# A change to a kernel

A Trainium2 kernel in raw Bass. Each change is traced through the code before it is run; then its result is given, and at the end why.

## The inputs

From the reference program:

~~~python
kernel_name = 'mk_decoder_postln_d2_seqx_r2_0e640f'
~~~

The reference program's inputs, by name, type and shape:

~~~text
x: float32 [8, 100, 512]
ctx_1024: float32 [8, 722, 512]
L0_attn_Wq: float32 [512, 512]
L0_attn_bq: float32 [512]
L0_attn_Wk: float32 [512, 512]
L0_attn_bk: float32 [512]
L0_attn_Wv: float32 [512, 512]
L0_attn_bv: float32 [512]
L0_attn_Wo: float32 [512, 512]
L0_attn_bo: float32 [512]
L0_xattn_WQ: float32 [512, 512]
L0_xattn_WK: float32 [512, 512]
L0_xattn_WV: float32 [512, 512]
L0_ffn_gate_w: float32 [512, 8]
L0_ffn_gate_b: float32 [8]
L0_ffn_w1: float32 [8, 512, 512]
L0_ffn_b1: float32 [8, 512]
L0_ffn_w2: float32 [8, 512, 512]
L0_ffn_b2: float32 [8, 512]
L0_ffn_w3: float32 [8, 512, 512]
L0_ffn_b3: float32 [8, 512]
L1_attn_Wq: float32 [512, 512]
L1_attn_Wk: float32 [512, 512]
L1_attn_Wv: float32 [512, 512]
L1_attn_Wo: float32 [512, 512]
L1_attn_W_down_kv: float32 [512, 128]
L1_attn_W_up_k: float32 [128, 512]
L1_attn_W_up_v: float32 [128, 512]
L1_xattn_Wq: float32 [1024, 512]
L1_xattn_bq: float32 [1024]
L1_xattn_Wk: float32 [1024, 512]
L1_xattn_bk: float32 [1024]
L1_xattn_Wv: float32 [1024, 512]
L1_xattn_bv: float32 [1024]
L1_xattn_Wo: float32 [512, 1024]
L1_xattn_bo: float32 [512]
L1_ffn_kernel: bfloat16 [512, 512]
L1_ffn_input_scale: float32 [1]
L1_ffn_kernel_scale: float32 [1]
L1_ffn_bias: bfloat16 [512]
~~~

## The kernel

This version passes the check below. Parts that the changes do not touch are left out, as marked.

~~~python
from contextlib import ExitStack
import numpy as np
import concourse.bass as bass
from concourse import mybir
ALU = mybir.AluOpType
ACT = mybir.ActivationFunctionType
AX = mybir.AxisListType
F32 = mybir.dt.float32
FR = mybir.dt.float32r
BF16 = mybir.dt.bfloat16
I32 = mybir.dt.int32
U32 = mybir.dt.uint32
P = 128
B, T, D = 8, 100, 512
S = 722
NH, HD = 16, 32
C = D // P
# ... lines 18 to 20 left out
KT = -(-S // P)
LAST = S - (KT - 1) * P
# ... lines 23 to 79 left out
def program(nc, g, out):
    ctx = ExitStack()
    with ctx:
# ... lines 83 to 89 left out
        def sem(name):
            held.append(nc.alloc_semaphore(name=name))
            return held[-1]
# ... lines 93 to 112 left out
        def product_stage(name, jobs, banks=8, first=0, ready=None, sync=None, vector=None):
            filled, hi_done, lo_done = sem(name + "_filled"), sem(name + "_hi"), sem(name + "_lo")
# ... lines 115 to 184 left out
        def split_stage(name, items):
            hi_done, lo_done = sem(name + "_hi"), sem(name + "_lo")
# ... lines 187 to 197 left out
        def landed_first(landed, job):
            emit = job[0]
            def late(pe, view):
                nc.tensor.wait_ge(*landed)
                return emit(pe, view)
            return (late,) + job[1:]
        def fold_stage(name, chunks, a_rows, b_rows, dst, b_pair=None, extras=(), extra_jobs=()):
            where = ExitStack()
            RAW = 3
# ... lines 207 to 209 left out
            landed = [sem(f"{name}_landed{i}") for i in range(RAW)]
            hi_done, lo_done, through, out_hi, out_lo, extra_s = (sem(f"{name}_{s}") for s in (
                "hi", "lo", "through", "out_hi", "out_lo", "extra"))
            both = 1 if b_pair is not None else 2
            with nc.Block() as block:
                @block.sync
                def _(sp):
                    for k in range(chunks):
                        if k >= RAW:
                            sp.wait_ge(through, k - RAW + 1)
                        sp.dma_start(ra[:, k % RAW, :], a_rows(k)).then_inc(landed[k % RAW], 16)
                        if b_pair is None:
                            sp.dma_start(rb[:, k % RAW, :], b_rows(k)).then_inc(landed[k % RAW], 16)
                @block.scalar
                def _(act):
                    for k in range(chunks):
                        s = k % RAW
                        act.wait_ge(landed[s], 16 * both * (k // RAW + 1))
# ... lines 228 to 275 left out
        def issue_stage(name, groups):
            landed = [nc.alloc_semaphore(name=f"{name}{i}") for i in range(len(groups))]
            with nc.Block() as block:
                @block.sync
                def _(sp):
                    for s, loads in zip(landed, groups):
                        for dst, src in loads:
                            sp.dma_start(dst, src).then_inc(s, 16)
            return [(s, 16 * len(loads)) for s, loads in zip(landed, groups)]
        def await_stage(landed):
            with nc.Block() as block:
                @block.sync
                def _(sp):
                    sp.wait_ge(*landed)
        def norm_stage(name, emit, residual, gain=None, turned=True, z=None, plain=None, sync=None,
                       scalar=None, vector=None, side=()):
            made, added, stat, aggr = (sem(f"{name}_{s}") for s in ("made", "added", "stat", "aggr"))
            rooted, normed, turned_s, hi_done, lo_done, side_made, side_hi, side_lo = (
                sem(f"{name}_{s}") for s in ("rooted", "normed", "turned", "hi", "lo", "side", "side_hi", "side_lo"))
# ... lines 295 to 434 left out
        started, cleared = sem("started"), nc.alloc_semaphore(name="rows_cleared")
        rows_dram = nc.dram_tensor("expert_rows", [SPARE + P, XW], F32).ap()
# ... lines 437 to 507 left out
        def attention_stage(name, q, k, v, yT, masked, decay, phase, rows_landed=None, plus=None, sync=None, share_at=None):
# ... lines 509 to 514 left out
            sc = [sem(f"{name}_scores{r}") for r in range(HPC)]
            (clip, faded, red, sub, ex, tp, kept, pv, summed, rc, spread, shared, yn, residual) = (
                sem(f"{name}_{s}") for s in (
# ... lines 518 to 538 left out
            with nc.Block() as block:
# ... lines 540 to 542 left out
                def _(pe):
# ... lines 544 to 559 left out
                    def turn(b, rs):
                        for r in rs:
                            key = ("w", b, r)
                            pe.wait_ge(ex, unit(b, r))
                            ring_free(pe, key)
                            for c in range(C):
                                mm = nc.tensor.transpose(bank(key)[0:T, c * T:(c + 1) * T],
                                                         E_[:, b % 2, r, c, :], ident[0:T, 0:T])
                            mm.then_inc(tp, 1)
# ... lines 569 to 594 left out
                    for b in range(B):
                        for rs in HALVES:
                            if b + 1 < B:
                                scores(b + 1, rs)
                            turn(b, rs)
# ... lines 600 to 667 left out
                def _(act):
# ... lines 669 to 680 left out
                    def keep(key):
                        kind, b, r = key
                        act.wait_ge(tp, at[key] + 1)
                        rows_ = T if kind == "w" else P
                        if kind == "w" and b >= 2 and r == 0:
                            act.wait_ge(summed, b - 1)
                        if kind == "s" and b >= 2:
                            act.wait_ge(yn, b - 1)
                        to = aT[:, b % 2, r, :, :] if kind == "w" else share[:, b % 2, :, :]
                        nc.scalar.activation(to, bank(key)[0:rows_, :].rearrange("p (c t) -> p c t", c=C),
                                             ACT.Identity).then_inc(kept, 1)
                    expo(0, range(HPC))
                    for b in range(B):
                        for rs in HALVES:
                            for r in rs:
                                keep(("w", b, r))
                            if rs is HALVES[-1] and b >= 1:
                                keep(("s", b - 1, 0))
                            if b + 1 < B:
                                expo(b + 1, rs)
                    keep(("s", B - 1, 0))
# ... lines 702 to 713 left out
        def rope_stage():
            made, biased, swapped, t1s, t2s, added = (sem("rope_" + s) for s in (
# ... lines 716 to 718 left out
            masked = sem("mask")
# ... lines 720 to 756 left out
                        nc.gpsimd.tensor_tensor(by_batch(t1[:, n % 2, :]), by_batch(f[:, n % 4, :]),
                                                table(cos_q if jobs[n][3] else cos), ALU.mult).then_inc(t1s, 1)
                @block.sync
                def _(sp):
                    sp.dma_start(bo_rows[:], g["L0_attn_bo"].partition_broadcast(P)).then_inc(bo0_landed, 16)
                @block.vector
                def _(dve):
                    nc.vector.tensor_copy(causal[:], causal_f.unsqueeze(1).to_broadcast([T, C, T])).then_inc(masked, 1)
                    for n, (w, m, h, q) in enumerate(jobs):
                        dve.wait_ge(swapped, n + 1)
                        if n >= 2:
                            dve.wait_ge(added, n - 1)
                        nc.vector.tensor_tensor(by_batch(t2[:, n % 2, :]), by_batch(ps[:, 4 + n % 4, 0:HALF]),
                                                table(sin_q if q else sin), ALU.mult).then_inc(t2s, 1)
                        dve.wait_ge(t2s, n + 1)
                        dve.wait_ge(t1s, n + 1)
                        to = (qf if q else kf)[:, m, h * HALF:(h + 1) * HALF]
                        nc.vector.tensor_tensor(to, t1[:, n % 2, :], t2[:, n % 2, :], ALU.add).then_inc(added, 1)
        rope_stage()
        wst.close()
        att = ExitStack()
        RAWS = 5
        own_raws = [shelf[:, i] for i in range(3)]
        lent_raws = [sb_at(f"ctx_lent{i}", [P, KT, D], xT_at + 4 * C * N * i) for i in range(2)]
        raws = own_raws + lent_raws
        ctx_landed = [[nc.alloc_semaphore(name=f"ctx{l}_landed{i}") for i in range(RAWS)] for l in range(2)]
        def load_context(sp, layer, b):
            whole = (KT - 1) * P
            landed = ctx_landed[layer][b % RAWS]
            sp.dma_start(raws[b % RAWS][:, 0:KT - 1, :],
                         g["ctx_1024"][b, 0:whole, :].rearrange("(j p) d -> p j d", p=P)).then_inc(landed, 16)
            sp.dma_start(raws[b % RAWS][0:LAST, KT - 1, :],
                         g["ctx_1024"][b, whole:S, :]).then_inc(landed, 16)
        def context_ahead(layer, rows):
            def load(sp):
                for b in range(rows):
                    load_context(sp, layer, b)
            return load
        attention_stage("att0", qf, kf, v, yT, True, None, att, bo0_landed, plus=bv_out[:], sync=context_ahead(0, 3))
        att.close()
        lnd = ExitStack()
        raw_q, raw_k, raw_v = (sb(f"x0_raw_{n}", [P, C, D], F32, lnd) for n in "qkv")
        in_fold = [(nc.alloc_semaphore(name=f"in_fold_{n}"), 16) for n in "vqk"]
        def fold_ahead(sp):
            for to, key, landed in ((raw_v, "WV", in_fold[0]), (raw_q, "WQ", in_fold[1]), (raw_k, "WK", in_fold[2])):
                sp.dma_start(to[:], natural(g["L0_xattn_" + key])).then_inc(landed[0], 16)
        norm_stage("norm0", lambda pe, bank, b: emit_products(pe, bank, [
            (yT[:, k, b * T:(b + 1) * T], wo[:, k, :]) for k in range(C)]), x, sync=fold_ahead)
        wv0 = sb_at("x0_wv", [P, C, D], wv_at)
        m0 = Pair(sb_at("x0_m_hi", [P, C, D], wv_at + 4 * C * D, FR), sb_at("x0_m_lo", [P, C, D], xf_at, FR))
        qT = sb_at("x0_qT", [P, C, N], qk_at)
        jobs = [landed_first(in_fold[0], j) if n == 0 else j for n, j in enumerate(turn_weight(raw_v, wv0))]
        for m in range(C):
            job = tile_job([(raw_q[:, k, m * P:(m + 1) * P], raw_k[:, k, :]) for k in range(C)], m0[:, m, :], cols=D)
            if m == 0:
                job = landed_first(in_fold[1], landed_first(in_fold[2], job))
            jobs.append(job)
        product_stage("m0", jobs + project(m0, xT, qT), ready={2 * C: 2 * C})
        lnd.close()
        ph.close()
        free_semaphores()
        def float8_steps(dst, v_, m_):
            return [
                lambda: nc.vector.tensor_scalar(m_.bitcast(I32), v_.bitcast(I32), 0x7F800000, None, ALU.bitwise_and),
                lambda: nc.vector.tensor_scalar(m_, m_, 2.0 ** -6, 1.5 * 2.0 ** 20, ALU.max, ALU.mult),
                lambda: nc.vector.tensor_tensor(v_, v_, m_, ALU.add),
                lambda: nc.vector.tensor_tensor(v_, v_, m_, ALU.subtract),
                lambda: nc.vector.tensor_scalar(m_.bitcast(I32), v_.bitcast(I32), 0x7FFFFFFF, None, ALU.bitwise_and),
                lambda: nc.vector.tensor_scalar(m_, m_, 448.0, 3e38, ALU.is_gt, ALU.mult),
                lambda: nc.vector.scalar_tensor_tensor(dst, m_, 3e38, v_, ALU.mult, ALU.add)]
        RING = 3
# ... lines 828 to 833 stand in the diff
            pn = sb(name + "_pn", [T, 2, S], F32, phase)
            pT = sb(name + "_pT", [P, 2, KT, T], F32, phase)
            st = sb(name + "_st", [T, 2, 4], F32, phase)
            landed = ctx_landed[0]
            (turned, ct_act, ct_dve, scored, peak, less, ex, root, even, turned_p, kept_p, used, a_kept) = (
# ... lines 839 to 844 stand in the diff
            scores_of = lambda: ps[0:T, SB:SB + 2, :].rearrange("q i k -> q (i k)")[:, 0:S]
            def tile_of(b, j):
                return ps[:, (KT * b + j) % RING, :].rearrange("p (c k) -> p c k", c=C)[:, :, 0:keys(j)]
# ... lines 848 to 857 stand in the diff
                        for j in js if b < B else ():
                            n = KT * b + j
                            if j == 0:
                                pe.wait_ge(landed[b % RAWS], 32 * (b // RAWS + 1))
                            if n >= RING:
                                tile_kept(pe, (n - RING) // KT, (n - RING) % KT)
                            for c in range(C):
                                mm = nc.tensor.transpose(ps[:, n % RING, c * P:c * P + keys(j)],
                                                         raw[b % RAWS][0:keys(j), j, c * P:(c + 1) * P],
                                                         ident[0:keys(j), 0:keys(j)])
                            mm.then_inc(turned, 1)
                    def scores(b):
                        tile_kept(pe, b, KT - 2)
                        tile_kept(pe, b, KT - 1)
                        if b >= 1:
                            pe.wait_ge(ex, b)
                        for k0, w in ((0, 512), (512, S - 512)):
                            mm = emit_products(nc.tensor, ps[0:T, SB + k0 // 512, 0:w], [
                                (qT[:, k, b * T:(b + 1) * T], ct[b % 2][:, k, k0:k0 + w]) for k in range(C)])
                        mm.then_inc(scored, 1)
                    def turn_p(b):
                        pe.wait_ge(even, b + 1)
                        if b >= 1:
                            pe.wait_ge(kept_p, 2 * b)
                        for i, rows_, j0, j1 in PARTS:
                            for j in range(j0, j1):
                                mm = nc.tensor.transpose(ps[0:rows_, 5 + i, (j - j0) * T:(j - j0 + 1) * T],
                                                         pn[:, b % 2, j * P:j * P + rows_], ident[0:T, 0:T])
                            mm.then_inc(turned_p, 1)
                    def value(b, c):
                        if c == 0:
                            pe.wait_ge(kept_p, 2 * (b + 1))
                            if b >= 1:
                                pe.wait_ge(a_kept, b)
                        for j in range(KT):
                            mm = nc.tensor.matmul(ps[:, VB, c * T:(c + 1) * T],
                                                  raw[b % RAWS][0:keys(j), j, c * P:(c + 1) * P],
                                                  pT[0:keys(j), b % 2, j, :], start=j == 0, stop=j == KT - 1,
                                                  skip_group_check=True)
                        if c == C - 1:
                            mm.then_inc(used, 1)
                    turn(0, range(KT))
                    scores(0)
                    turn(1, range(KT))
                    turn_p(0)
                    for b in range(B):
                        if b + 1 < B:
                            scores(b + 1)
                        turn(b + 2, (0, 1))
                        value(b, 0)
                        turn(b + 2, (2, 3))
                        value(b, 1)
                        turn(b + 2, (4, 5))
                        value(b, 2)
                        value(b, 3)
                        if b + 1 < B:
                            turn_p(b + 1)
                @block.scalar
                def _(act):
                    def high(b, js):
                        for j in js if b < B else ():
                            if j in BY_DVE:
                                continue
# ... lines 921 to 926 stand in the diff
                        act.wait_ge(less, b + 1)
                        if b >= 2:
                            act.wait_ge(turned_p, 2 * (b - 1))
                            act.wait_ge(root, b - 1)
                        nc.scalar.activation(pn[:, b % 2, :], scores_of(), ACT.Exp, bias=st[:, b % 2, 1:2], scale=scale,
                                             accum_out=st[:, b % 2, 2:3]).then_inc(ex, 1)
                    def keep_p(b):
                        if b >= 2:
                            act.wait_ge(used, b - 1)
                        for i, rows_, j0, j1 in PARTS:
                            act.wait_ge(turned_p, 2 * b + i + 1)
                            nc.scalar.activation(pT[0:rows_, b % 2, j0:j1, :], ps[0:rows_, 5 + i, 0:(j1 - j0) * T].rearrange(
                                "p (j t) -> p j t", t=T), ACT.Identity).then_inc(kept_p, 1)
                    high(0, range(KT))
                    high(1, (0, 1))
                    expo(0)
                    high(1, range(2, KT))
                    keep_p(0)
                    for b in range(B):
                        high(b + 2, (0, 1))
                        if b + 1 < B:
                            expo(b + 1)
                        high(b + 2, range(2, KT))
                        if b + 1 < B:
                            keep_p(b + 1)
                @block.vector
                def _(dve):
                    def low(b, js):
                        for j in js if b < B else ():
                            if j not in BY_DVE:
                                continue
# ... lines 958 to 963 stand in the diff
                        dve.wait_ge(scored, b + 1)
                        nc.vector.tensor_reduce(st[:, b % 2, 0:1], scores_of(), AX.X, ALU.max).then_inc(peak, 1)
                        dve.wait_ge(peak, b + 1)
                        nc.vector.tensor_scalar(st[:, b % 2, 1:2], st[:, b % 2, 0:1], -scale, None,
                                                ALU.mult).then_inc(less, 1)
                    def share(b):
                        dve.wait_ge(ex, b + 1)
                        nc.vector.reciprocal(st[:, b % 2, 3:4], st[:, b % 2, 2:3]).then_inc(root, 1)
                        dve.wait_ge(root, b + 1)
                        nc.vector.tensor_scalar(pn[:, b % 2, :], pn[:, b % 2, :], st[:, b % 2, 3:4], None,
                                                ALU.mult).then_inc(even, 1)
                    def keep_a(b):
                        dve.wait_ge(used, b + 1)
                        nc.vector.tensor_copy(aT_out[:, :, b * T:(b + 1) * T],
                                              ps[:, VB, 0:C * T].rearrange("p (c t) -> p c t", c=C)).then_inc(a_kept, 1)
                    low(0, range(KT))
                    peaks(0)
                    low(1, (0, 1))
                    share(0)
                    low(1, range(2, KT))
                    for b in range(B):
                        if b + 1 < B:
                            peaks(b + 1)
                        low(b + 2, (0, 1))
                        if b + 1 < B:
                            share(b + 1)
                        low(b + 2, range(2, KT))
                        keep_a(b)
        def context_columns(name, qT, aT_out, scale, phase, rowsum, qbk, rows_landed, beside):
            raw = raws
            ct = [sb(f"{name}_ct{i}", [P, C, S], F32, phase) for i in range(2)]
            pk = sb(name + "_pk", [P, 2, KT, T], F32, phase)
            pT = sb(name + "_pT", [P, 2, KT, T], F32, phase)
            one = sb(name + "_one", [P, 1], F32, phase)
            st = sb(name + "_st", [P, 2, 3, KT], F32, phase)
            landed = ctx_landed[1]
            (zeroed, turned, ct_act, ct_dve, scored, shifted, peak, less, ex, sums, root, even, used, summed, counted,
             a_kept, residual) = (sem(f"{name}_{s}") for s in (
                 "zeroed", "turned", "ct_act", "ct_dve", "scored", "shifted", "peak", "less", "exp", "sums", "root", "even",
# ... lines 1003 to 1008 stand in the diff
                return ps[:, (KT * b + j) % RING, :].rearrange("p (c k) -> p c k", c=C)[:, :, 0:keys(j)]
            with nc.Block() as block:
                @block.sync
                def _(sp):
                    for b in range(2, B):
# ... lines 1014 to 1023 stand in the diff
                            if n >= RING:
                                tile_kept(pe, (n - RING) // KT, (n - RING) % KT)
                            for c in range(C):
                                mm = nc.tensor.transpose(ps[:, n % RING, c * P:c * P + keys(j)],
                                                         raw[b % RAWS][0:keys(j), j, c * P:(c + 1) * P],
                                                         ident[0:keys(j), 0:keys(j)])
                            mm.then_inc(turned, 1)
# ... lines 1031 to 1039 stand in the diff
                                                          start=k == 0, stop=k == C - 1, skip_group_check=True)
                            mm.then_inc(scored, 1)
                    def value(b, c):
                        if c == 0:
                            pe.wait_ge(even, b + 1)
                            if b >= 1:
                                pe.wait_ge(a_kept, b)
                        for j in range(KT):
                            mm = nc.tensor.matmul(ps[:, VB, c * T:(c + 1) * T],
                                                  raw[b % RAWS][0:keys(j), j, c * P:(c + 1) * P],
                                                  pT[0:keys(j), b % 2, j, :], start=j == 0, stop=j == KT - 1,
                                                  skip_group_check=True)
                        if c == C - 1:
                            mm.then_inc(used, 1)
                            if b >= 1:
                                pe.wait_ge(counted, b)
                            for j in range(KT):
                                mm = nc.tensor.matmul(ps[0:T, 5, 0:1], pT[0:keys(j), b % 2, j, :], one[0:keys(j), :],
                                                      start=j == 0, stop=j == KT - 1, skip_group_check=True)
                            mm.then_inc(summed, 1)
                    turn(0, range(KT))
                    scores(0)
                    turn(1, range(KT))
# ... lines 1063 to 1084 stand in the diff
                        act.wait_ge(less, b + 1)
                        for j in range(KT):
                            ins = nc.scalar.activation(pk[:, b % 2, j, :], pk[:, b % 2, j, :], ACT.Exp,
                                                       bias=st[:, b % 2, 1, j:j + 1], scale=scale)
                        ins.then_inc(ex, 1)
                    def keep_a(b):
                        act.wait_ge(used, b + 1)
                        nc.scalar.activation(aT_out[:, :, b * T:(b + 1) * T],
                                             ps[:, VB, 0:C * T].rearrange("p (c t) -> p c t", c=C),
                                             ACT.Identity).then_inc(a_kept, 1)
                    keep(0, range(KT))
# ... lines 1096 to 1105 stand in the diff
                    add_bias(rows_landed, residual)
# ... lines 1107 to 1118 stand in the diff
                        for i, rows_, j0, j1 in PARTS:
                            dve.wait_ge(scored, 2 * b + i + 1)
                            if b >= 2 and i == 0:
                                dve.wait_ge(even, b - 1)
                            nc.vector.tensor_tensor(
                                pk[0:rows_, b % 2, j0:j1, :],
                                ps[0:rows_, SB + i, 0:(j1 - j0) * T].rearrange("p (j t) -> p j t", t=T),
                                qbk[0:rows_, b * T:(b + 1) * T].unsqueeze(1).to_broadcast([rows_, j1 - j0, T]),
                                ALU.add).then_inc(shifted, 1)
                        dve.wait_ge(shifted, 2 * (b + 1))
                        nc.vector.tensor_reduce(st[:, b % 2, 0, :], pk[:, b % 2], AX.X, ALU.max).then_inc(peak, 1)
                        dve.wait_ge(peak, b + 1)
                        nc.vector.tensor_scalar(st[:, b % 2, 1, :], st[:, b % 2, 0, :], -scale, None,
                                                ALU.mult).then_inc(less, 1)
                    def share(b):
                        dve.wait_ge(ex, b + 1)
                        if b >= 2:
                            dve.wait_ge(summed, b - 1)
                        nc.vector.tensor_reduce(st[:, b % 2, 0, :], pk[:, b % 2], AX.X, ALU.add).then_inc(sums, 1)
                        dve.wait_ge(sums, b + 1)
                        nc.vector.reciprocal(st[:, b % 2, 2, :], st[:, b % 2, 0, :]).then_inc(root, 1)
                        dve.wait_ge(root, b + 1)
                        nc.vector.tensor_tensor(pT[:, b % 2], pk[:, b % 2],
                                                st[:, b % 2, 2, :].unsqueeze(2).to_broadcast([P, KT, T]),
                                                ALU.mult).then_inc(even, 1)
                    def count(b):
                        dve.wait_ge(summed, b + 1)
                        nc.vector.tensor_copy(rowsum[:, b:b + 1], ps[0:T, 5, 0:1]).then_inc(counted, 1)
                    nc.vector.memset(pk[:, :, KT - 1, :], 0.0).then_inc(zeroed, 1)
                    nc.vector.memset(one[:], 1.0).then_inc(zeroed, 1)
                    dve.wait_ge(zeroed, 2)
                    keep(0, range(KT))
                    shift(0)
                    share(0)
                    keep(1, range(KT))
# ... lines 1154 to 1163 stand in the diff
        st2 = ExitStack()
        context_rows("ctx0", qT, xf, float(D) ** -0.5, st2)
        st2.close()
        qks.close()
        free_semaphores()
        late = ExitStack()
        n1, m1 = (sb_at("x1_" + n, [P, C, D], wv_at + 4 * C * D * i) for i, n in enumerate(("n1", "m1")))
        bvo = sb("x1_bvo", [P, D], F32, late)
        aux, uz, bb = sb("x1_aux", [P, C], F32, late), sb("x1_u", [P, C], F32, late), sb("x1_bb", [P, 1], F32, late)
        decay = sb("decay", [T, T], F32, late)
        turned_at = shelf_at + 4 * OWN * XW
        rk, rv = (sb_at("l1_raw_" + n, [P, C, D], turned_at + 4 * C * D * i) for i, n in enumerate("kv"))
        rq_at = TOP - 4 * C * D
        rq = sb_at("l1_raw_q", [P, C, D], rq_at)
        rd, ru = (sb_at("l1_raw_" + n, [P, C, P], rq_at - 4 * C * P * (i + 1)) for i, n in enumerate(("down", "up_k")))
        rw = bo_rows[:].rearrange("p (c d) -> p c d", c=C)
        pq = Pair(*(sb_at("l1_pq_" + half, [P, C, D], shelf_at + 4 * C * D * i, FR) for i, half in enumerate(("hi", "lo"))))
        pu, pw = (Pair(*(sb_at(f"l1_{n}_{half}", [P, 1, D], turned_at + 4 * D * (C + 2 * i + j), FR)
                         for j, half in enumerate(("hi", "lo")))) for i, n in enumerate(("pu", "pw")))
        chunked = lambda t: Pair(*(h[:, 0, :].rearrange("l (c d) -> l c d", c=C) for h in (t.hi, t.lo)))
        picks_at = rq_at - 4 * 2 * C * P - 4 * C * (HD + P)
        prep_at = picks_at - 4 * C * (D + 2 * LAT)
        sT = sb_at("l1_sT", [P, C, D], prep_at)
        wd = Pair(*(sb_at("l1_wd_" + half, [P, C, LAT], prep_at + 4 * C * (D + LAT * i), FR) for i, half in enumerate(("hi", "lo"))))
        ro = sb_at("l1_ro", [P, C, D], rq_at)
        ph = ExitStack()
        indT = sb("indT", [E, N], FR, ph)
        chosen_tile = sb("chosen_tile", [MT, N], FR, ph)
        Vn = pair("v_natural", [MT, D], ph)
        ff = ExitStack()
        NL = 3
        w_at = nc.sbuf_base
        SLOTS = 6
        w = sb("ffn_w", [P, SLOTS, C, D], F32, ff)
        expert_w = [g[f"L0_ffn_w{i}"].rearrange("e (c p) o -> p e c o", p=P) for i in (1, 2, 3)]
        units = [(t - l, l) for t in range(MT + NL - 1) for l in range(NL) if 0 <= t - l < MT]
        unit_at = {u: n for n, u in enumerate(units)}
        w_landed = [sem(f"ffn_landed{s}") for s in range(SLOTS)]
        def expert_of(sp, i):
            return sp.value_load(table[0:1, 0, i:i + 1], min_val=0, max_val=E - 1)
        def load_unit(sp, n, expert):
            i, l = units[n]
            sp.dma_start(w[:, n % SLOTS, :, :], expert_w[l][:, bass.ds(expert, 1)].rearrange("p a c o -> p (a c) o")
                         ).then_inc(w_landed[n % SLOTS], 16)
        second_at = w_at + 4 * NL * C * D
        wo1 = sb_at("x1_wo", [P, C, 2 * D], xT_at)
        wv1 = sb_at("x1_wv", [P, HC, D], TOP - 4 * HC * D)
        wq1 = sb_at("x1_wq", [P, HC, D], second_at)
        wk1 = (sb_at("x1_wk0", [P, C, D], second_at + 4 * HC * D), sb_at("x1_wk1", [P, C, D], xT_at + 4 * HC * D))
        woT = sb_at("x1_woT", [P, HC, D], turned_at)
        rows3 = sb_at("x1_rows", [3 * HD, D], shelf_at)
        in_wo1, in_wv1, in_wq1, in_wk1, in_decay, in_kv, in_qup = (nc.alloc_semaphore(name="x1_" + n) for n in (
            "in_wo", "in_wv", "in_wq", "in_wk", "in_decay", "in_kv", "in_qup"))
        PER = C * N // XW
        rows_own = sb_at("rows_own", [P, OWN, XW], shelf_at)
        def rows_of_tile(i):
            if i < OWN:
                return rows_own[:, i, :]
            half = xT.hi if i < OWN + PER else xT.lo
            at = (i - OWN) % PER * XW
            return half[:, :, :].rearrange("p c n -> p (c n)")[:, at:at + XW].bitcast(F32)
        places = sb("places", [T, 2, B], U32, ff)
        table = sb("tile_table", [P, 2, MT], I32, ff)
        bsel = sb("tile_bias", [P, C, MT, NL], F32, ff)
        mineT = sb("tile_expert_turned", [E, MT], FR, ff)
        mine = sb("tile_expert", [P, MT, E], F32, ff)
        scattered = sem("rows_scattered")
        gt = ExitStack()
        route = sb("route", [P, 4 * E * E + 2 * E + MT * (2 * E + 1)], F32, gt)
        early32, early = sb("earlier32", [T, T], F32, gt), sb("earlier", [T, T], BF16, gt)
# ... lines 1234 to 1259 left out
        chain, mm_s, lg_s = sem("gate_chain"), sem("gate_mm"), sem("gate_act")
# ... lines 1261 to 1274 left out
        folded, fold_kept = sem("folded"), sem("fold_kept")
        FOLD = ([("turn", c) for c in range(HC)] + [("n1", m) for m in range(C)] + [("rows", 0), ("m1", 0), ("cols", 0), ("bvo", 0)]
# ... lines 1277 to 1279 left out
        gathered = [sem(f"rows_gathered{i}") for i in range(MT)]
# ... lines 1281 to 1283 left out
        with nc.Block() as block:
# ... lines 1285 to 1344 left out
                step(nc.vector.tensor_tensor(square, by(tables["before"], E), across(tiles_of), ALU.mult))
# ... lines 1346 to 1375 left out
            def _(pe):
# ... lines 1377 to 1383 left out
                def fold_one(n):
# ... lines 1385 to 1390 left out
                    if kind == "turn":
# ... lines 1392 to 1424 left out
                fold(*[("turn", c) for c in range(5)])
# ... lines 1426 to 1429 left out
                fold(*[("turn", c) for c in range(5, HC)])
# ... lines 1431 to 1447 left out
            def _(act):
# ... lines 1449 to 1454 left out
                for n, (kind, m) in enumerate(FOLD):
# ... lines 1456 to 1465 left out
                    else:
                        to, src = {"turn": woT, "n1": n1, "m1": m1}[kind][:, m, :], bank
# ... lines 1468 to 1494 left out
        turned, kept, made, h1_kept, h2_kept, gated, gate_col, gate_rows, rows_kept, weighed, counted, v_flip, v_hi, v_lo, by_tile, tile_kept = (
            sem("ffn_" + s) for s in ("turned", "kept", "made", "h1_kept", "h2_kept", "gated", "gate_col", "gate_rows",
                                      "rows_kept", "weighed", "counted", "v_flip", "v_hi", "v_lo", "by_tile", "tile_kept"))
        summed, prep_hi, prep_lo = sem("kv_sum"), sem("prep_hi"), sem("prep_lo")
# ... lines 1499 to 1507 left out
        with nc.Block() as block:
            @block.sync
            def _(sp):
# ... lines 1511 to 1516 left out
                for n in range(NL, len(units)):
# ... lines 1518 to 1524 left out
                    elif more == MT and last:
                        to, src, landed = last.pop(0)
                        sp.dma_start(to if to is rw else to[:], src).then_inc(landed, 16)
# ... lines 1528 to 1530 left out
            def _(pe):
                def turn(i):
                    pe.wait_ge(gathered[i], 16)
                    if i >= 2:
                        pe.wait_ge(kept, i - 1)
                    for c in range(C):
                        mm = nc.tensor.transpose(ps[:, 3 + i % 2, c * P:(c + 1) * P], rows_of_tile(i)[:, c * P:(c + 1) * P],
                                                 ident[:, :])
                    mm.then_inc(turned, 1)
                def spread_gate(i):
# ... lines 1541 to 1543 left out
                    else:
                        pe.wait_ge(tile_kept, 2)
# ... lines 1546 to 1562 left out
                turn(0)
                for n, (i, l) in enumerate(units):
                    if n + 1 < len(units) and units[n + 1][1] == 0:
                        turn(units[n + 1][0])
# ... lines 1567 to 1578 left out
            def _(act):
                def keep(i):
                    act.wait_ge(turned, i + 1)
                    if i >= 2:
                        unit_made(act, i - 2, 0)
                    nc.scalar.activation(xh[:, i % 2, :, :], ps[:, 3 + i % 2, :].rearrange("p (c t) -> p c t", c=C),
                                         ACT.Identity).then_inc(kept, 1)
# ... lines 1586 to 1597 left out
                keep(0)
                for n, (i, l) in enumerate(units):
                    if n + 1 < len(units) and units[n + 1][1] == 0:
                        keep(units[n + 1][0])
# ... lines 1602 to 1616 left out
                    if n == 0:
                        for h in range(2):
                            act.wait_ge(by_tile, h + 1)
                            nc.scalar.activation(chosen_tile[:, h * HALF:(h + 1) * HALF], ps[0:MT, 5 + h, 0:HALF],
                                                 ACT.Identity).then_inc(tile_kept, 1)
# ... lines 1622 to 1701 left out
        fjobs = lambda js, dst: [(e, vw, dst[:, n // 2, n % 2 * HALF:(n % 2 + 1) * HALF], bi, s)
                                 for n, (e, vw, d, bi, s) in enumerate(js)]
# ... lines 1704 to 1725 left out
        halves, ones = sem("m1_halves"), sem("ones1")
# ... lines 1727 to 1751 left out
        k_step = sem("kernel_step")
# ... lines 1753 to 1779 left out
        rounded, scaled_in, step_s, tps, cps, mms, evs, bss, wide, ident_s = (sem("f8_" + s) for s in (
# ... lines 1781 to 1844 left out
        final_norm(nc, sem, ps, x, y32, stats, mv, rstd, minus_half, out)
# ... lines 1846 to 1849 left out
def final_norm(nc, sem, ps, x, y, stats, mv, rstd, minus_half, out):
    stat, aggr, rooted, normed, stored = (sem("last_" + s) for s in ("stat", "aggr", "rooted", "normed", "stored"))
    with nc.Block() as block:
# ... lines 1853 to 1870 left out
        def _(sp):
            for b in range(B):
                sp.wait_ge(normed, b + 1)
                sp.dma_start(out[b], x[0:T, b, :]).then_inc(stored, 16)
            sp.wait_ge(stored, 16 * B)
def kernel(**inputs):
# ... lines 1877 to 1880 left out
    for name, value in list(inputs.items()) + list(constants().items()):
        a = np.ascontiguousarray(value)
        arrays[f"in_{name}_dram"] = a
        args[name] = nc.dram_tensor(f"in_{name}_dram", a.shape, mybir.dt.from_np(a.dtype), kind="ExternalInput").ap()
    o = nc.dram_tensor("out_0_dram", (B, T, D), F32, kind="ExternalOutput").ap()
# ... lines 1886 to 1888 left out
~~~

## The check

Each version is built for the chip and then run in the instruction-level simulator with its race detector on. The run must end, and the outputs must be finite and agree with the reference within bounds. A version can fail by a data race, a semaphore race, a deadlock, NaN or inf, wrong values, a read of memory that it has not written, or a refusal by the build. The simulator fills memory that was never written with NaN and refuses most reads of bytes that still belong to an earlier tile. The race detector takes semaphore waits and drains, with what follows from them, as order. Queue order serves between TensorE's matmuls and transposes, except in the row-tile case below; on another engine it does not order a compute instruction's write after an earlier compute instruction's read, whatever the distance. It also counts as data races, when nothing orders them, two engines on one PSUM bank and 32-partition quadrant, reads included; two matmuls from different row tiles of one tiling mode into one bank and quadrant; and two Pool instructions in which different Q7 cores both read or both write the same 16 partitions, the cores being counted from each operand's start partition. A wait on an engine's compute instruction covers its earlier compute instructions. Most reads of SBUF or PSUM bytes last written under another tensor's name are refused, padding included.

## Change 1, to the kernel above

~~~diff
--- before.py
+++ after.py
@@ -828,6 +828,7 @@
         SB, VB = 3, 7
         keys = lambda j: P if j < KT - 1 else LAST
         PARTS = ((0, P, 0, KT - 1), (1, LAST, KT - 1, KT))
+        turned_rows = nc.dram_tensor("context_turned", [B, P, C, S], F32).ap()
         def context_rows(name, qT, aT_out, scale, phase):
             raw = raws
             ct = [sb(f"{name}_ct{i}", [P, C, S], F32, phase) for i in range(2)]
@@ -839,6 +840,7 @@
                 sem(f"{name}_{s}") for s in (
                     "turned", "ct_act", "ct_dve", "scored", "peak", "less", "exp", "root", "even", "turned_p", "kept_p",
                     "used", "a_kept"))
+            stored = [sem(f"{name}_stored{i}") for i in range(2)]
             BY_DVE = (1, 3, 5)
             def tile_kept(eng, b, j):
                 eng.wait_ge(ct_dve if j in BY_DVE else ct_act, KT // 2 * b + j // 2 + 1)
@@ -848,10 +850,21 @@
             with nc.Block() as block:
                 @block.sync
                 def _(sp):
-                    for b in range(3, B):
-                        if b >= RAWS:
-                            sp.wait_ge(used, b - RAWS + 1)
+                    def store(b):
+                        sp.wait_ge(ct_act, KT // 2 * (b + 1))
+                        sp.wait_ge(ct_dve, KT // 2 * (b + 1))
+                        sp.dma_start(turned_rows[b], ct[b % 2][:, :, :]).then_inc(stored[b % 2], 16)
+                    for b in range(3, RAWS):
                         load_context(sp, 0, b)
+                    store(0)
+                    store(1)
+                    for b in range(B - 2):
+                        if b + RAWS < B:
+                            sp.wait_ge(used, b + 1)
+                            load_context(sp, 0, b + RAWS)
+                        store(b + 2)
+                    for i in range(2):
+                        sp.wait_ge(stored[i], 16 * (B // 2))
                 @block.tensor
                 def _(pe):
                     def turn(b, js):
@@ -921,6 +934,7 @@
                             act.wait_ge(turned, KT * b + j + 1)
                             if b >= 2 and j == 0:
                                 act.wait_ge(scored, b - 1)
+                                act.wait_ge(stored[b % 2], 16 * (b // 2))
                             nc.scalar.activation(ct[b % 2][:, :, j * P:j * P + keys(j)], tile_of(b, j),
                                                  ACT.Identity).then_inc(ct_act, 1)
                     def expo(b):
@@ -958,6 +972,7 @@
                             dve.wait_ge(turned, KT * b + j + 1)
                             if b >= 2 and j == BY_DVE[0]:
                                 dve.wait_ge(scored, b - 1)
+                                dve.wait_ge(stored[b % 2], 16 * (b // 2))
                             nc.vector.tensor_copy(ct[b % 2][:, :, j * P:j * P + keys(j)], tile_of(b, j)
                                                   ).then_inc(ct_dve, 1)
                     def peaks(b):
@@ -1003,6 +1018,8 @@
                  "used", "rowsum", "counted", "a_kept", "residual"))
             BY_DVE = (1, 3, 5)
             HALF_T = KT // 2
+            TURNED = 2
+            came = [sem(f"{name}_turned_row{i}") for i in range(2)]
             def tile_kept(eng, b, j):
                 eng.wait_ge(ct_dve if j in BY_DVE else ct_act, HALF_T * b + j // 2 + 1)
             def tile_of(b, j):
@@ -1014,10 +1031,12 @@
                         if b >= RAWS:
                             sp.wait_ge(used, b - RAWS + 1)
                         load_context(sp, 1, b)
+                        sp.wait_ge(scored, 2 * (b - 1))
+                        sp.dma_start(ct[b % 2][:, :, :], turned_rows[b]).then_inc(came[b % 2], 16)
                 @block.tensor
                 def _(pe):
                     def turn(b, js):
-                        for j in js if b < B else ():
+                        for j in js if b < TURNED else ():
                             n = KT * b + j
                             if j == 0:
                                 pe.wait_ge(landed[b % RAWS], 32 * (b // RAWS + 1))
@@ -1031,9 +1050,12 @@
                     def scores(b):
                         if b >= 1:
                             pe.wait_ge(shifted, 2 * b)
+                        if b >= TURNED:
+                            pe.wait_ge(came[b % 2], 16 * (b // 2))
                         for i, rows_, j0, j1 in PARTS:
                             for j in range(j0, j1):
-                                tile_kept(pe, b, j)
+                                if b < TURNED:
+                                    tile_kept(pe, b, j)
                                 for k in range(C):
                                     mm = nc.tensor.matmul(ps[0:rows_, SB + i, (j - j0) * T:(j - j0 + 1) * T],
                                                           ct[b % 2][:, k, j * P:j * P + rows_], qT[:, k, b * T:(b + 1) * T],
@@ -1063,22 +1085,15 @@
                     for b in range(B):
                         if b + 1 < B:
                             scores(b + 1)
-                        turn(b + 2, (0, 1))
-                        value(b, 0)
-                        turn(b + 2, (2, 3))
-                        value(b, 1)
-                        turn(b + 2, (4, 5))
-                        value(b, 2)
-                        value(b, 3)
+                        for c in range(C):
+                            value(b, c)
                 @block.scalar
                 def _(act):
                     def keep(b, js):
-                        for j in js if b < B else ():
+                        for j in js:
                             if j in BY_DVE:
                                 continue
                             act.wait_ge(turned, KT * b + j + 1)
-                            if b >= 2 and j == 0:
-                                act.wait_ge(scored, 2 * (b - 1))
                             nc.scalar.activation(ct[b % 2][:, :, j * P:j * P + keys(j)], tile_of(b, j),
                                                  ACT.Identity).then_inc(ct_act, 1)
                     def expo(b):
@@ -1096,10 +1111,8 @@
                     expo(0)
                     keep(1, range(KT))
                     for b in range(B):
-                        keep(b + 2, (0, 2))
                         if b + 1 < B:
                             expo(b + 1)
-                        keep(b + 2, (4,))
                         keep_a(b)
                 @block.gpsimd
                 def _(pool):
@@ -1107,12 +1120,10 @@
                 @block.vector
                 def _(dve):
                     def keep(b, js):
-                        for j in js if b < B else ():
+                        for j in js:
                             if j not in BY_DVE:
                                 continue
                             dve.wait_ge(turned, KT * b + j + 1)
-                            if b >= 2 and j == BY_DVE[0]:
-                                dve.wait_ge(scored, 2 * (b - 1))
                             nc.vector.tensor_copy(ct[b % 2][:, :, j * P:j * P + keys(j)], tile_of(b, j)
                                                   ).then_inc(ct_dve, 1)
                     def shift(b):
@@ -1154,10 +1165,7 @@
                     for b in range(B):
                         if b + 1 < B:
                             shift(b + 1)
-                        keep(b + 2, (1,))
-                        if b + 1 < B:
                             share(b + 1)
-                        keep(b + 2, (3, 5))
                         beside(dve, b)
                         count(b)
         rows_of = lambda w: (lambda k: w[k * P:(k + 1) * P, :])
~~~

### Trace

1. The hunks in order.
- 828: new DRAM tensor `context_turned`, [8, 128, 4, 722] F32.
- 839: semaphores `stored[0..1]` in `context_rows`.
- 848: SP now loads contexts 3 to 7 and also stores each `ct[b % 2]` to `turned_rows[b]`.
- 921 and 958: ACT and DVE wait on `stored[b % 2]` before refilling `ct`.
- 1003: `TURNED = 2`, semaphores `came[0..1]`.
- 1014: in `context_columns`, SP also loads `ct[b % 2]` from DRAM; `turn` is limited to b < 2.
- 1031: `scores` waits on `came` for b >= 2, and on `tile_kept` only for b < 2.
- 1063: the PE loop drops `turn(b + 2, ...)`.
- 1063 to 1154: ACT and DVE drop `keep(b + 2, ...)` and its `scored` waits; `share(b + 1)` directly follows `shift(b + 1)`.

2. Sizes and legality of the store. S = 722, KT = 6, LAST = 82, C = 4. Both `ct[b % 2][:, :, :]` and `turned_rows[b]` are [128, 4, 722] F32. It is an SP DMA between SBUF and DRAM with the partitions in dim 0, no cast and contiguous rows. The six tiles cover columns 0..639 and 640..721 on all 128 partitions, since each transpose output is [128, keys]. Every byte stored is therefore written. Closed.

3. Is each store after its writers? `ct_act` gains 3 per b (j = 0, 2, 4) and `ct_dve` 3 per b (j = 1, 3, 5). `store(b)` waits for 3(b+1) on both: 3 and 3 for b = 0, 15 and 15 for b = 4, 24 and 24 for b = 7. The increments are on the copies themselves. Ordered.

4. Is each refill after the store that reads the slot? For b = 2 the wait is `stored[0] >= 16`, met by store(0) alone. For b = 5 it is `stored[1] >= 32`, stores 1 and 3. For b = 7 it is `stored[1] >= 48`, stores 1, 3 and 5. Could two stores on one semaphore be in flight? `store(b + 2)` waits for copies of b + 2, and those copies waited for store(b) in full. At most one is in flight, so partial counts cannot mix. The ACT wait comes before j = 0 and the DVE wait before j = 1, the first writes of each engine. Closed.

5. Can the SP order in `context_rows` lock up? SP: loads 3, 4; store 0, store 1; then `used >= 1`, load 5, store 2; `used >= 2`, load 6, store 3; `used >= 3`, load 7, store 4; then stores 5, 6, 7. `used` = 1 needs value(0), behind turn(2), whose ring slots need the copies of b = 2, which need stores 0 and 1 at most: both are already issued. `used` = 3 needs turn(4), whose copies need `stored[0] >= 32`, that is store 2, issued before the `used >= 2` wait. Turn(5) needs load 5, issued before store 2. No cycle. The last waits are 64 on each `stored`, matching four stores each, so DRAM is complete before the block ends.

6. `ct` in `context_columns`. SP for b = 2: `scored >= 2`, the two parts of scores(0), then `ct[0]` is overwritten. Scores(0) had waited on `tile_kept` for all six tiles, so both the write and the read of the old slot are ordered. For b = 5: `scored >= 8`, scores(0) to scores(3); scores(3) was the last reader of `ct[1]`. For b = 7: `scored >= 12`, through scores(5). Scores(b) waits for `came[b % 2] >= 16 * (b // 2)`: b = 2 gives 16, b = 4 gives 32, b = 7 gives 48, the exact number of loads so far. Loads on one `came` are separated by the scores between them. Closed.

7. Are the loaded data right? `load_context` takes `g["ctx_1024"]` for both layers, and both kernels put the same transpose into `ct`. The row loaded is the one saved. Values match.

8. The removed block and the waits that left with it. `turn(b, js)` held, at j == 0, `pe.wait_ge(landed[b % RAWS], 32 * (b // RAWS + 1))`. With `for j in js if b < TURNED else ()` that wait runs for b = 0 and 1 only. Is `raw` still read for b >= 2? Yes: `value(b, c)` uses `raw[b % RAWS][0:keys(j), j, c * P:(c + 1) * P]` as its stationary operand for every b. Its waits are `even >= b + 1` and `a_kept >= b` at c == 0, then `counted` near the end. None names `landed`.

9. Does another path cover it? For b = 2, SP issues `load_context(sp, 1, 2)` (two DMAs, 32 on `landed[2]`), waits on `scored >= 2`, then issues the `ct[0]` load with `came[0]`. Scores(2) waits `came[0] >= 16`; then `scored`, `shifted`, `less`, `ex`, `even` lead to value(2). This chain starts from completion of the `ct` DMA. The raw load is only an earlier DMA from the same issuer. The Trainium skill's page "DMA: Bandwidth & Descriptors" says completion is not FIFO per issuing engine and that the ordering available is the completion semaphore of the DMA concerned. There is some engine-level ordering of the semaphore write against earlier writes on each SDMA engine; does it help here? The raw tail DMA is `raws[b % RAWS][0:LAST, KT - 1, :]`, 82 partitions: the engine count must divide 82, so it is 2; the main one and the `ct` load have 128 partitions, so 16. On silicon much might be covered by that, but the detector accepts semaphore waits and drains, and the page warns against relying on queue placement.

10. Could the rule that a wait on an engine's compute instruction covers its earlier compute instructions save it? The SP instruction merely launches the transfer; the transfer completes asynchronously with its own `then_inc(landed, 16)`. SP never waits on `landed`. The wait `scored >= 2` between the two issues has no link to the raw load either. So the write of `raws[2]` by the DMA and the read in value(2, 0) have no ordering; likewise b = 3 to 7. For b = 5 the reuse write is behind `used >= 1`, which guards the old reader only.

11. Remaining loops. DVE, trip b = 0: shift(1), share(1), beside, count(0). Share(1) needs `ex` = 2 from expo(1), after shift(1). Count(0) needs value(0), which needs `even` = 1 from the prologue. Trip 3: share(4) waits `summed >= 3`, value(2), which needs `counted >= 2` from count(1), earlier on DVE. Last trip: beside, then count(7). ACT: expo(b + 1), then keep_a(b), whose `used` comes from value(b) after scores(b + 1). PE: scores(b + 1) needs `shifted` 2(b + 1), already issued on DVE. SP trip b = 5 needs `used >= 1` and `scored >= 8`, both reached without load 5. No lockup. The body of `beside` is not printed; its name and arguments give PE no wait on `landed`.

12. Ranking. The store, the reload of `ct` and the loop order hold. The unordered pair is the raw context DMA for b >= 2 against the matmuls of `value(b, 0)`, first at b = 2. It is missing on every schedule, even where the data would land in time. Stale bytes of an earlier tile would appear only if the DMA were late, which the long softmax chain makes unlikely. The forecast is a data race in SBUF.

Verdict before the run: it fails with a data race (chance of passing: 7 in 100).

### Result

The version failed with a semaphore race.

~~~text
SemaphoreRace: The program ends on core 0 but no engine of the core is ordered after these semaphore increments. Wait for each on core 0 before the program ends (a plain Pool drain also waits for Pool's own DMAs):
  semaphore $126 ctx1_landed0: SP (I-10032) (incremented it to 64)
  semaphore $127 ctx1_landed1: SP (I-10037) (incremented it to 64)
  semaphore $128 ctx1_landed2: SP (I-10019) (incremented it to 32), SP (I-10041) (incremented it to 48), SP (I-10042) (incremented it to 64)
  semaphore $129 ctx1_landed3: SP (I-10023) (incremented it to 32)
  semaphore $130 ctx1_landed4: SP (I-10027) (incremented it to 32)
~~~

## Trying a fix

Step 8 found this: ctx1_landed2 to 4 lose their waits for b = 2 to 4 (32), and ctx1_landed0 to 2 theirs for b = 5 to 7 (64). value still reads raw, so its c == 0 branch must wait on landed for b >= TURNED.

~~~diff
--- before.py
+++ after.py
@@ -1064,4 +1064,6 @@
                     def value(b, c):
                         if c == 0:
+                            if b >= TURNED:
+                                pe.wait_ge(landed[b % RAWS], 32 * (b // RAWS + 1))
                             pe.wait_ge(even, b + 1)
                             if b >= 1:
~~~

Two DMAs of 16 give 32 for b = 2 to 4 and 64 for b = 5 to 7, and each wait precedes the first raw read. Load b + 5 follows used >= b + 1, so counts cannot mix. SP issues load b before the ct load that scores(b) needs, so value(b) adds no cycle. The other orders, recounted, hold. Chance of passing: 90 in 100.

The patched version passed the check.

The pass confirms that one wait per context row, before `value` first reads `raw`, is enough for the check; the patched version was not run on a chip. It does not show whether the raw data was already ordered by `came`. The patch cures the fault and keeps the saved `ct` rows and dropped transposes. It gives up only PE's freedom to start `value(b, 0)` before row b has landed. The printed code shows no second place to mend.

## Why change 1 failed

The deciding rule is the message's own: an engine of the core must be ordered after each DMA's increment before the program ends. Before the change, the wait at j == 0 in `turn` ran for b = 0 to 7 and stood ahead of `value(b, 0)`, so it served both readers of `raw`.

Chip harm is unclear. The skill's DMA page says a semaphore increment lands after every earlier write of that SDMA engine, so the full `came` may cover the raw data.

The trace in hindsight. The trace reached the cause in step 8, but forecast a data race where the run gave a semaphore race. Steps 10 and 12 went wrong. Step 10 says the write of `raws[2]` and the read in `value` "have no ordering", and step 12 calls the pair "missing on every schedule".

Step 9 had mentioned the engine-level ordering of semaphore writes and left it untested. Its own counts, 2 engines for the 82-partition tail and 16 for the `ct` load, put the tail on engines that the `ct` load also uses. SP issues that load afterwards, and `scores(b)` waits for the full `came`. By the page's wording this plausibly orders the data. It may be why no data race was reported, but no run shows it.

What was certain was narrower: in `context_columns` no printed wait names `landed` for b >= 2. The message lists seven of the twelve `landed` increments of rows 2 to 7; why it counts the other five as ordered is not shown. No step asked what the checker says of an increment that no engine is ordered after. Steps 7 and 8 hold, and the patched version's pass supports the values of step 7.

To carry over. When a change drops the consumer that held a DMA's semaphore wait but keeps the DMA, list each remaining increment with the wait that covers it to the end of the program. Before calling the data racy, test whether the full semaphore count of a later SP DMA already orders it, which, where SP did not already know its own earlier DMA complete, it can do only if that DMA also runs on every engine that moved the bytes in question.
